# A change to a kernel

A Trainium2 kernel in raw Bass. Each change is traced through the code before it is run; then its result is given, and at the end why.

## The inputs

From the reference program:

~~~python
kernel_name = 'mk_gnn_preln_d4_gnn_r8_35d8ca'
~~~

The reference program's inputs, by name, type and shape:

~~~text
x: float32 [12500, 64]
src: int32 [212500]
dst: int32 [212500]
edge_attr_32: float32 [212500, 32]
L0_gnn_Wh: float32 [4, 64, 64]
L0_gnn_weight: float32 [256, 64]
L1_gnn_W: float32 [64, 128]
L1_gnn_b: float32 [64]
L2_gnn_W1: float32 [64, 128]
L2_gnn_as1: float32 [8, 16]
L2_gnn_ad1: float32 [8, 16]
L2_gnn_b1: float32 [128]
L2_gnn_W2: float32 [128, 128]
L2_gnn_as2: float32 [8, 16]
L2_gnn_ad2: float32 [8, 16]
L2_gnn_b2: float32 [128]
L2_gnn_W3: float32 [128, 64]
L2_gnn_as3: float32 [1, 64]
L2_gnn_ad3: float32 [1, 64]
L2_gnn_b3: float32 [64]
L2_gnn_Wp: float32 [64, 64]
L2_gnn_bp: float32 [64]
L3_gnn_u: float32 [64]
L3_gnn_W1a: float32 [96, 128]
L3_gnn_b1a: float32 [128]
L3_gnn_W1b: float32 [128, 128]
L3_gnn_b1b: float32 [128]
L3_gnn_W1c: float32 [128, 64]
L3_gnn_b1c: float32 [64]
L3_gnn_W2a: float32 [129, 128]
L3_gnn_b2a: float32 [128]
L3_gnn_W2b: float32 [128, 64]
L3_gnn_b2b: float32 [64]
~~~

## The kernel

This version passes the check below. Parts that the changes do not touch are left out, as marked.

~~~python
from contextlib import ExitStack
import numpy as np
import concourse.bass as bass
from concourse import mybir
F32 = mybir.dt.float32
BF16 = mybir.dt.bfloat16
I32 = mybir.dt.int32
ALU = mybir.AluOpType
ACT = mybir.ActivationFunctionType
AX = mybir.AxisListType
P = 128
N = 12500
# ... lines 13 to 16 left out
NP = NT * P
GT = 16
# ... lines 19 to 30 left out
QT = 4
QUADS = GT // QT
# ... lines 33 to 39 left out
CHUNKS = [slice(t, t + CHUNK) for t in range(0, NT, CHUNK)]
# ... lines 41 to 46 left out
class Tally:
    def __init__(self, ph, name, per_turn=0, inc=1, ahead=0):
        self.sem, self.per_turn, self.inc, self.ahead = ph.sem(name), per_turn, inc, ahead
    def at(self, it, n):
        return it * (self.per_turn * self.inc) + (n * self.inc + self.ahead)
# ... lines 52 to 67 left out
    def sem(self, name):
        s = self.nc.alloc_semaphore(f"{self.name}_{name}")
        self.sems.append(s)
        return s
# ... lines 72 to 111 left out
def arrived(gathered, it, k):
    buf, turn = k % len(G4), k // len(G4)
    missing = GT - REAL[buf] if isinstance(it, int) and it + turn == TURNS - 1 else 0
    return gathered[buf].at(it, 1 + turn) - 16 * missing
# ... lines 116 to 136 left out
class Kernel:
# ... lines 138 to 172 left out
        ph = Phase(self.nc, "const")
# ... lines 174 to 193 left out
        ph.run(gpsimd=gpsimd, vector=vector)
# ... lines 195 to 258 left out
    def first_pass(self, table, out, last):
        ph = Phase(self.nc, "e0")
        U = len(G4) * QUADS
# ... lines 262 to 271 left out
        gathered = [Tally(ph, f"gathered{k}", 1, 16 * GT) for k in G4]
# ... lines 273 to 278 left out
        turns = ph.sem("turns")
# ... lines 280 to 345 left out
        def at(q):
            return q // QUADS, slice((q % QUADS) * QT, (q % QUADS + 1) * QT)
        def buf(k):
            return k % len(G4)
        def stepped(e, *parts):
            far = max(reach for reach, part in parts)
            def step(it, s, end=None):
                for reach, part in parts:
                    if s + reach >= 0 and (end is None or s + reach < end):
                        part(e, it, s + reach)
            for s in range(-far, 0):
                step(0, s)
            with e.Fori(0, TURNS - 1) as it:
                for s in range(U):
                    step(it, s)
            for s in range(U):
                step(TURNS - 1, s, U)
        def sync(e):
# ... lines 364 to 383 left out
            with e.Fori(0, TURNS - 1) as it:
                for k in G4:
# ... lines 386 to 388 left out
                    e.wait_ge(gathered[k].sem, gathered[k].at(it, 1))
# ... lines 390 to 409 left out
            for k in G4:
                e.wait_ge(split.sem, split.at(TURNS - 1, k + 1))
                e.wait_ge(keyed.sem, keyed.at(TURNS - 1, k + 1))
                e.wait_ge(gathered[k].sem, arrived(gathered, TURNS - 1, k))
# ... lines 414 to 418 left out
        def gpsimd(e):
# ... lines 420 to 427 left out
            def group(it, k, tiles):
                e.wait_ge(loaded[k].sem, loaded[k].at(it, 1))
                for t in range(tiles):
                    if t % QT == 0:
                        e.wait_ge(summed.sem, summed.at(it, (k + 1) * QUADS - U + t // QT))
                        e.sem_inc(turns, 1)
                    gather(e, got[k][:, t, :], table[:, :], rows[k][:, t, 1:2]).then_inc(gathered[k].sem, 16)
            with e.Fori(0, TURNS - 1) as it:
                for k in G4:
                    group(it, k, GT)
            for k in G4:
                group(TURNS - 1, k, REAL[k])
        def dve_split(e, it, k):
            e.wait_ge(loaded[buf(k)].sem, loaded[buf(k)].at(it, 1 + k // len(G4)))
            e.wait_ge(summed.sem, summed.at(it, (k + 1) * QUADS - U))
            e.tensor_copy(key[buf(k)][:, :], rows[buf(k)][:, :, 0]).then_inc(keyed.sem, 1)
            ends = rows[buf(k)][:, :, :].rearrange("p t c -> p c t")
# ... lines 445 to 461 left out
        def dve_equal(e, it, q):
# ... lines 463 to 468 left out
            e.tensor_tensor(equal[k % 2][:, tiles, :], ps_key[q % 2][:, :, :], over(key[buf(k)][:, tiles], P),
                            ALU.is_equal).then_inc(equaled.sem, 1)
        def vector(e):
# ... lines 472 to 480 left out
            stepped(e, (9, dve_hots), (5, dve_equal))
# ... lines 482 to 578 left out
        def scalar(e):
# ... lines 580 to 586 left out
            stepped(e, (10, act_hots), (5, act_halve), (0, act_copy))
# ... lines 588 to 590 left out
        def in_last_turn(it):
            return isinstance(it, int) and it == TURNS - 1
        def pe_spread(e, it, q):
# ... lines 594 to 597 left out
            for i in range(QT):
                t = tiles.start + i
                last_i = e.transpose(ps_key[q % 2][:, i, :], key[buf(k)][:, t:t + 1].to_broadcast([P, P]), self.ident[:, :])
# ... lines 601 to 623 left out
        def pe_sums(e, it, q):
            k, tiles = at(q)
            e.wait_ge(gathered[buf(k)].sem, arrived(gathered, it, k))
            e.wait_ge(equaled.sem, equaled.at(it, q + 1))
            e.wait_ge(copied.sem, copied.at(it, q - 1))
            for i in range(QT):
                t = tiles.start + i
                last_i = e.matmul(ps_sum[q % 2][:, i, 0:D], equal[k % 2][:, t, :], got[buf(k)][:, t, :], start=True, stop=True)
            last_i.then_inc(summed.sem, 1)
        def tensor(e):
# ... lines 634 to 637 left out
            stepped(e, (8, pe_counts), (5, pe_spread), (3, pe_nodes), (2, pe_offsets), (0, pe_sums))
        ph.run(sync=sync, gpsimd=gpsimd, vector=vector, scalar=scalar, tensor=tensor)
    def sort(self):
        ph = Phase(self.nc, "sort0")
# ... lines 642 to 661 left out
        U = 2 * GT
# ... lines 663 to 678 left out
        first, table0, ready, turns = (ph.sem(k) for k in ("first", "table0", "ready", "turns"))
# ... lines 680 to 692 left out
        def vector(e):
# ... lines 694 to 697 left out
            e.memset(one[:, :], 1.0).then_inc(ready, 1)
# ... lines 699 to 747 left out
        def tensor(e):
# ... lines 749 to 752 left out
            e.matmul(ps_table[:, 0:P], self.ident[:, :], self.start_pos[:, 0, :], start=True, stop=True).then_inc(first, 1)
# ... lines 754 to 774 left out
        def scalar(e):
            e.sem_inc(bc_seen.sem, bc_seen.ahead)
            e.sem_inc(hotted_t.sem, hotted_t.ahead)
            e.wait_ge(first, 1)
            e.activation(table[0][:, :], ps_table[:, 0:P], ACT.Copy).then_inc(table0, 1)
            e.wait_ge(table0, 1)
            e.sem_inc(tabled.sem, tabled.ahead)
            e.wait_ge(ready, 1)
# ... lines 783 to 801 left out
        def gpsimd(e):
# ... lines 803 to 805 left out
            with e.Fori(0, IT) as it:
                for k in B2:
                    e.wait_ge(filled.sem, filled.at(it, k + 1))
                    e.wait_ge(placed.sem, placed.at(it, k + 1))
                    e.sem_inc(turns, 1)
                    for t in range(GT):
                        if t and t % QT == 0:
                            e.wait_ge(look_read.sem, look_read.at(it, (k + 1) * GT + t - 2 * QT))
                            e.sem_inc(turns, 1)
                        scatter(e, self.pairs_d, dest[k][:, t:t + 1], pair[k][:, t, :]).then_inc(moved[k].sem, 16)
                        scatter(e, self.attr_d, dest[k][:, t:t + 1], attr[k][:, t, :]).then_inc(moved[k].sem, 16)
            for k in B2:
                e.wait_ge(moved[k].sem, moved[k].at(0, IT))
        ph.run(sync=sync, vector=vector, tensor=tensor, scalar=scalar, gpsimd=gpsimd, when=self.unsorted)
    def sort_rows(self):
        ph = Phase(self.nc, "sort1")
        n4 = len(G4)
        U = n4 * QUADS
        OCT = GT // 2
        source, equal_v, values_v = by_group(self.pairs_d), by_group(self.equal_d), by_group(self.values_q)
        raw = [ph.sb(f"raw{k}", [P, GT, 2], I32) for k in G4]
        part = [ph.sb(f"part{k}", [P, 2, GT], I32) for k in B2]
        num = [ph.sb(f"num{k}", [P, 3, GT]) for k in G4]
        equal = [ph.sb(f"equal{k}", [P, GT, P], BF16) for k in G4]
        value = [ph.sb(f"value{k}", [P, GT, 3 * D], BF16) for k in G4]
        rows = [ph.sb(f"rows{k}", [P, GT, 1 + D]) for k in G4]
        hot_hi = [self.feat[:, k * QT:(k + 1) * QT, 0:D].bitcast(BF16) for k in G4]
        hot_lo = [ph.sb(f"hot_lo{k}", [P, QT, P], BF16) for k in G4]
        hot_t = [ph.sb(f"hot_t{k}", [P, QT, P]) for k in G4]
        table = [ph.sb(f"table{k}", [P, P]) for k in G4]
        before = ph.sb("before", [P, QT, P])
        junk = [self.feat[:, k * QT:(k + 1) * QT, 0:D].bitcast(BF16) for k in range(2 * n4, 3 * n4)]
        junk_l = [ph.sb(f"junk_l{k}", [P, P]) for k in G4]
        rank, base = ([ph.sb(f"{name}{k}", [P, GT]) for k in G4] for name in ("rank", "base"))
        pos, dest = ([ph.sb(f"{name}{k}", [P, GT], I32) for k in G4] for name in ("pos", "dest"))
        tmp = [ph.sb(f"tmp{k}", [P, 2, GT], I32) for k in B2]
        one = ph.sb("one", [P, 1])
        dist, dist_h = ([self.feat[:, k * QT:(k + 1) * QT, 0:D].bitcast(BF16) for k in (first, first + 1)] for first in (n4, n4 + 2))
        middle = ph.sb("middle", [P, 1])
        ps_bc, ps_look = ([ph.ps(f"{name}{k}", [P, QT, P]) for k in B2] for name in ("ps_bc", "ps_look"))
        ps_table = ph.ps("ps_table", [P, BANK])
        ps_fill = ph.ps("ps_fill", [P, OCT, D])
        loaded = [Tally(ph, f"loaded{k}", 1, 16) for k in G4]
        brought = [Tally(ph, f"brought{k}", 1, 32) for k in G4]
        ints = Tally(ph, "ints", 2 * n4)
        split = Tally(ph, "split", n4, ahead=n4)
        bcast = Tally(ph, "bcast", U)
        bc_read = Tally(ph, "bc_read", U, ahead=2)
        bc_seen = Tally(ph, "bc_seen", U, ahead=2)
        hotted_t = Tally(ph, "hotted_t", U, ahead=2)
        dist_made = Tally(ph, "dist_made", U * QT)
        hotted_hi = Tally(ph, "hotted_hi", U)
        hotted_lo = Tally(ph, "hotted_lo", U)
        looked = Tally(ph, "looked", U, ahead=4)
        look_read = Tally(ph, "look_read", U, ahead=4)
        updated = Tally(ph, "updated", U, ahead=4)
        tabled = Tally(ph, "tabled", U, ahead=1)
        fills = Tally(ph, "fills", 2 * n4, ahead=2 * n4)
        carried = Tally(ph, "carried", 2 * n4, ahead=1)
        numbers = Tally(ph, "numbers", 5 * n4)
        placed = Tally(ph, "placed", n4)
        moved = [Tally(ph, f"moved{k}", 1, GT * 16, ahead=16) for k in G4]
        first, table0, ready, turns, tail_moved = (ph.sem(k) for k in ("first", "table0", "ready", "turns", "tail_moved"))
        spread = SpreadStarts(self, ph, 1, self.own_rows, self.values1, "own")
        TG = P // GT
        BLOCKS = NG // TG
        block_raw = [ph.sb(f"block_raw{k}", [P, TG, GT, 2], I32) for k in B2]
        block_key = [ph.sb(f"block_key{k}", [P, TG, GT]) for k in B2]
        block_line = [ph.sb(f"block_line{k}", [P, P]) for k in B2]
        block_link = [ph.sb(f"block_link{k}", [P, P], BF16) for k in B2]
        ahead_i, ahead_f = ph.sb("ahead_i", [P, BLOCKS], I32), ph.sb("ahead_f", [P, BLOCKS])
        block_key_made, block_up, block_down, block_linked, ahead_in, ahead_set, ahead_made = (
            ph.sem(k) for k in ("block_key_made", "block_up", "block_down", "block_linked", "ahead_in", "ahead_set", "ahead_made"))
        block_in, block_out = ([ph.sem(f"{name}{k}") for k in B2] for name in ("block_in", "block_out"))
        def at(q):
            k, i = divmod(q, QUADS)
            return k, range(i * QT, (i + 1) * QT)
        def stepped(e, *parts):
            far = max(reach for reach, part in parts)
            def step(it, s, end=None):
                for reach, part in parts:
                    if s + reach >= 0 and (end is None or s + reach < end):
                        part(e, it, s + reach)
            for s in range(-far, 0):
                step(0, s)
            with e.Fori(0, TURNS - 1) as it:
                for s in range(U):
                    step(it, s)
            for s in range(U):
                step(TURNS - 1, s, U)
        def block_load(e, b):
            e.dma_start(block_raw[b % 2][:, :, :, :].rearrange("p g t c -> p g (t c)"),
                        source[b * TG:(b + 1) * TG, :, :, :].rearrange("g p t c -> p g (t c)")).then_inc(block_in[b % 2], 16)
        def block_store(e, b):
            e.wait_ge(block_linked, 2 * (b + 1))
            e.dma_start(self.links_d[b * P:(b + 1) * P, :], block_link[b % 2][:, :]).then_inc(block_out[b % 2], 16)
        def block_numbers(e, b):
            e.wait_ge(block_in[b % 2], 16 * (b // 2 + 1))
            if b >= 2:
                e.wait_ge(block_up, b - 1)
            e.tensor_copy(block_key[b % 2][:, :, :], block_raw[b % 2][:, :, :, 0]).then_inc(block_key_made, 1)
        def block_turn(e, b):
            e.wait_ge(block_key_made, b + 1)
            if b >= 2:
                e.wait_ge(block_down, b - 1)
            e.transpose(ps_look[b % 2][:, 0, :], block_key[b % 2][:, :, :].rearrange("p g t -> p (g t)"), self.ident[:, :]).then_inc(block_up, 1)
        def block_copy(e, b):
            e.wait_ge(block_up, b + 1)
            if b >= 2:
                e.wait_ge(block_linked, 2 * (b - 1))
            e.activation(block_line[b % 2][:, :], ps_look[b % 2][:, 0, :], ACT.Copy).then_inc(block_down, 1)
        def block_links(e, b):
            e.wait_ge(block_down, b + 1)
            if b >= 2:
                e.wait_ge(block_out[b % 2], 16 * (b // 2))
            to, of = block_link[b % 2], block_line[b % 2]
            e.tensor_tensor(to[:, 1:P], of[:, 1:P], of[:, 0:P - 1], ALU.is_equal).then_inc(block_linked, 1)
            e.tensor_tensor(to[:, 0:1], of[:, 0:1], ahead_f[:, b:b + 1], ALU.is_equal).then_inc(block_linked, 1)
# ... lines 924 to 968 left out
        def dve_rank(e, it, q):
            k, tiles = at(q)
            e.wait_ge(bcast.sem, bcast.at(it, q + 1))
            e.wait_ge(bc_read.sem, bc_read.at(it, q))
            for t in tiles:
                n = t % QT + 1
                last = e.scalar_tensor_tensor(junk[n - 1][:, 0:n, :], ps_bc[q % 2][:, 0:n, :], num[k % n4][:, 2, t:t + 1],
                                              before[:, QT - n:QT, :], ALU.is_equal, ALU.mult, accum_out=rank[k % n4][:, t:t + 1])
            last.then_inc(bc_read.sem, 1)
        def dve_base(e, it, q):
            k, tiles = at(q)
            e.wait_ge(looked.sem, looked.at(it, q + 1))
            e.wait_ge(hotted_lo.sem, hotted_lo.at(it, q + 1))
            e.wait_ge(look_read.sem, look_read.at(it, q))
            for t in tiles:
                last = e.tensor_tensor_reduce(out=junk_l[t % QT][:, :], in0=ps_look[q % 2][:, t % QT, :], in1=hot_lo[q % 4][:, t % QT, :],
                                              scale=1.0, scalar=0.0, op0=ALU.mult, op1=ALU.add, accum_out=base[k][:, t:t + 1])
            last.then_inc(look_read.sem, 1)
            if q % QUADS == QUADS - 1:
                place(e, it, k)
        def place(e, it, k):
            d, p, (t0, t1) = dest[k][:, :], pos[k][:, :], (tmp[k % 2][:, 0], tmp[k % 2][:, 1])
            e.wait_ge(look_read.sem, look_read.at(it, (k + 1) * QUADS))
            e.wait_ge(moved[k].sem, moved[k].at(it, 0))
            e.tensor_tensor(p, base[k][:, :], rank[k][:, :], ALU.add).then_inc(numbers.sem, 1)
            e.tensor_copy(rows[k][:, :, 0], num[k][:, 2])
            e.wait_ge(numbers.sem, numbers.at(it, 5 * k + 1))
            e.tensor_scalar(d, p, 0x7FFFFFFF ^ (GROUP - 1), None, ALU.bitwise_and).then_inc(numbers.sem, 1)
            e.tensor_scalar(t0, p, P - 1, 4, ALU.bitwise_and, ALU.logical_shift_left).then_inc(numbers.sem, 1)
            e.tensor_scalar(t1, p, 7, GT - 1, ALU.logical_shift_right, ALU.bitwise_and).then_inc(numbers.sem, 1)
            e.wait_ge(numbers.sem, numbers.at(it, 5 * k + 4))
            e.tensor_tensor(d, d, t0, ALU.bitwise_or).then_inc(numbers.sem, 1)
            e.wait_ge(numbers.sem, numbers.at(it, 5 * k + 5))
            e.tensor_tensor(d, d, t1, ALU.bitwise_or).then_inc(placed.sem, 1)
        def vector(e):
            e.sem_inc(split.sem, split.ahead)
            e.sem_inc(bc_read.sem, bc_read.ahead)
            e.sem_inc(look_read.sem, look_read.ahead)
            e.memset(one[:, :], 1.0).then_inc(ready, 1)
            e.memset(before[:, 0:QT - 1, :], 1.0).then_inc(ready, 1)
            e.tensor_copy(before[:, QT - 1, :], self.below[:, :]).then_inc(ready, 1)
            e.tensor_scalar(middle[:, :], self.iota_part[:, :], -float(P), (1.0 - P) / 2, ALU.mult, ALU.add).then_inc(ready, 1)
            e.sem_inc(hotted_t.sem, hotted_t.ahead)
            e.wait_ge(ready, 4)
            e.memset(ahead_i[:, :], 0).then_inc(ahead_set, 1)
            e.wait_ge(ahead_in, 32)
            e.tensor_copy(ahead_f[:, :], ahead_i[:, :]).then_inc(ahead_made, 1)
            e.wait_ge(ahead_made, 1)
            for b in range(BLOCKS + 1):
                if b < BLOCKS:
                    block_numbers(e, b)
                if b:
                    block_links(e, b - 1)
            stepped(e, (4, next_numbered), (3, dve_hot), (2, dve_hot_t), (2, dve_rank), (0, dve_base))
            e.sem_inc(look_read.sem, QUADS)
        def pe_spread(e, it, q):
            k, tiles = at(q)
            e.wait_ge(split.sem, split.at(it, k + 1))
            e.wait_ge(bc_read.sem, bc_read.at(it, q - 1))
            e.wait_ge(bc_seen.sem, bc_seen.at(it, q - 1))
            for t in tiles:
                last = e.transpose(ps_bc[q % 2][:, t % QT, :], num[k % n4][:, 2, t:t + 1].to_broadcast([P, P]), self.ident[:, :])
            last.then_inc(bcast.sem, 1)
        def pe_update(e, it, q):
            e.wait_ge(tabled.sem, tabled.at(it, q))
            e.wait_ge(hotted_lo.sem, hotted_lo.at(it, q + 1))
            e.wait_ge(hotted_hi.sem, hotted_hi.at(it, q + 1))
            for i in range(QT):
                last = e.matmul(ps_table[:, 0:P], hot_hi[q % 4][:, i, :], hot_lo[q % 4][:, i, :], start=False, stop=True,
                                skip_group_check=True)
            last.then_inc(updated.sem, 1)
        def pe_look(e, it, q):
            e.wait_ge(tabled.sem, tabled.at(it, q))
            e.wait_ge(hotted_t.sem, hotted_t.at(it, q + 1))
            e.wait_ge(look_read.sem, look_read.at(it, q - 1))
            for i in range(QT):
                last = e.matmul(ps_look[q % 2][:, i, :], hot_t[q % 4][:, i, :], table[q % 4][:, :], start=True, stop=True)
            last.then_inc(looked.sem, 1)
        def pe_carry(e, it, q):
            o, odd = divmod(q, 2)
            if odd:
                k = o // 2
                e.wait_ge(brought[k].sem, brought[k].at(it, 1))
                e.wait_ge(carried.sem, carried.at(it, o))
                for i in range(OCT):
                    t = (o % 2) * OCT + i
                    for a in range(3):
                        last = e.matmul(ps_fill[:, i, :], equal[k][:, t, :], value[k][:, t, a * D:(a + 1) * D],
                                        start=a == 0, stop=a == 2)
                last.then_inc(fills.sem, 1)
        def tensor(e):
            e.sem_inc(looked.sem, looked.ahead)
            e.sem_inc(updated.sem, updated.ahead)
            e.sem_inc(fills.sem, fills.ahead)
            e.matmul(ps_table[:, 0:P], self.ident[:, :], self.start_pos[:, 1, :], start=True, stop=True).then_inc(first, 1)
            for b in range(BLOCKS):
                block_turn(e, b)
            e.wait_ge(block_down, BLOCKS)
            stepped(e, (3, pe_spread), (2, pe_update), (1, pe_look), (0, pe_carry))
        def act_hot(e, it, q):
            k, tiles = at(q)
            e.wait_ge(split.sem, split.at(it, k + 1))
            for t in tiles:
                e.activation(dist_h[q % 2][:, t % QT, :], self.iota_free[:, :], ACT.Abs, scale=-1.0,
                             bias=num[k % n4][:, 0, t:t + 1]).then_inc(dist_made.sem, 1)
            e.wait_ge(dist_made.sem, dist_made.at(it, (q + 1) * QT))
            e.wait_ge(updated.sem, updated.at(it, q - 3))
            e.activation(hot_hi[q % 4][:, :, :], dist_h[q % 2][:, :, :], ACT.Relu, scale=-1.0, bias=one[:, :]).then_inc(hotted_hi.sem, 1)
        def act_hot_t(e, it, q):
            e.wait_ge(bcast.sem, bcast.at(it, q + 1))
            e.wait_ge(hotted_t.sem, hotted_t.at(it, q - 1))
            e.activation(dist[q % 2][:, :, :], ps_bc[q % 2][:, :, :], ACT.Abs, bias=middle[:, :]).then_inc(bc_seen.sem, 1)
        def act_table(e, it, q):
            e.wait_ge(updated.sem, updated.at(it, q + 1))
            e.wait_ge(looked.sem, looked.at(it, q - 2))
            e.activation(table[(q + 1) % 4][:, :], ps_table[:, 0:P], ACT.Copy).then_inc(tabled.sem, 1)
        def act_carry(e, it, q):
            o, odd = divmod(q, 2)
            if odd:
                k, i = divmod(o, 2)
                e.wait_ge(fills.sem, fills.at(it, o + 1))
                if i == 0:
                    e.wait_ge(moved[k].sem, moved[k].at(it, 0))
                e.activation(rows[k][:, i * OCT:(i + 1) * OCT, 1:], ps_fill[:, :, :], ACT.Copy).then_inc(carried.sem, 1)
        def scalar(e):
            e.sem_inc(bc_seen.sem, bc_seen.ahead)
            e.sem_inc(carried.sem, carried.ahead)
            e.wait_ge(first, 1)
            e.activation(table[0][:, :], ps_table[:, 0:P], ACT.Copy).then_inc(table0, 1)
            e.wait_ge(table0, 1)
            e.sem_inc(tabled.sem, tabled.ahead)
            e.wait_ge(ready, 4)
            for b in range(BLOCKS):
                block_copy(e, b)
            stepped(e, (3, act_hot), (3, act_hot_t), (2, act_table), (0, act_carry))
        def gpsimd(e):
            for k in G4:
                e.dma_start(ph.prime(), self.ident[0:16, 0:1]).then_inc(moved[k].sem, 16)
            spread.gpsimd(e, lambda e, j: None)
            def group(it, k, tiles):
                e.wait_ge(placed.sem, placed.at(it, k + 1))
                e.wait_ge(carried.sem, carried.at(it, (k + 1) * 2))
                e.sem_inc(turns, 1)
                for t in range(tiles):
                    scatter(e, self.sorted_rows, dest[k][:, t:t + 1], rows[k][:, t, :]).then_inc(moved[k].sem, 16)
                if tiles < GT:
                    e.dma_start(by_group(self.sorted_rows)[it * n4 + k, :, tiles:, :], rows[k][:, tiles:, :]).then_inc(tail_moved, 16)
            with e.Fori(0, TURNS - 1) as it:
                for k in G4:
                    group(it, k, GT)
            for k in G4:
                group(TURNS - 1, k, REAL[k])
            for k in G4:
                e.wait_ge(moved[k].sem, moved[k].at(0, TURNS) - 16 * (GT - REAL[k]))
            e.wait_ge(tail_moved, 16 * sum(tiles < GT for tiles in REAL))
            spread.end(e)
        ph.run(sync=sync, vector=vector, tensor=tensor, scalar=scalar, gpsimd=gpsimd)
        self.own_kept.stack.close()
    def carried_pass(self, values, out, last):
        ph = Phase(self.nc, "e1")
        tiles_in = TileValues(self, ph, 1, self.table_p3, values)
        keys = TileKeys(self, ph, 1, by_group(self.sorted_rows), F32)
        group_f = ph.sb("group_f", [NG, GT])
        group_in, group_known = ph.sem("group_in"), ph.sem("group_known")
        n4 = len(G4)
        U = n4 * QUADS
        CUTS = 8
        rows_v, values_v, out_v = by_group(self.sorted_rows), by_group(values), by_group(out)
        ends_v = last.rearrange("a (g t) c -> g a t c", t=GT)
        rows = [ph.sb(f"rows{k}", [P, GT, 1 + D]) for k in G4]
        value = [ph.sb(f"value{k}", [P, GT, 3 * D], BF16) for k in G4]
        equal = [ph.sb(f"equal{k}", [P, QT, P], BF16) for k in range(U)]
        cut = [ph.sb(f"cut{k}", [P, 3, QT, D], BF16) for k in range(CUTS)]
        rest = [ph.sb(f"rest{k}", [P, QT, D]) for k in G4]
        outs = [ph.sb(f"outs{k}", [P, GT, D]) for k in G4]
        ps_key = [ph.ps(f"ps_key{k}", [P, QT, P]) for k in G4]
        ps_fill = [ph.ps(f"ps_fill{k}", [P, QT, P]) for k in B2]
        ps_sum = [ph.ps(f"ps_sum{k}", [P, QT, P]) for k in B2]
        loaded = [Tally(ph, f"loaded{k}", 1, 32) for k in G4]
        stored = [Tally(ph, f"stored{k}", 1, 48, ahead=48) for k in G4]
        spread = Tally(ph, "spread", U)
        equaled = Tally(ph, "equaled", U, ahead=n4)
        fills = Tally(ph, "fills", U, ahead=U)
        added = Tally(ph, "added", U, ahead=2)
        cut_1 = Tally(ph, "cut_1", U, ahead=U)
        relued = Tally(ph, "relued", U // 2)
        less_even = Tally(ph, "less_even", U // 2, ahead=U // 2)
        less_odd = Tally(ph, "less_odd", U // 2)
        cut_2 = Tally(ph, "cut_2", U)
        cut_3 = Tally(ph, "cut_3", U, ahead=n4)
        summed = Tally(ph, "summed", U, ahead=U)
        copied = Tally(ph, "copied", U, ahead=2)
        def place(q):
            k, i = divmod(q, QUADS)
            return k % n4, slice(i * QT, (i + 1) * QT), k // n4
        def stepped(e, *parts):
            def step(it, s, end=None):
                for reach, part in parts:
                    if s + reach >= 0 and (end is None or s + reach < end):
                        part(it, s + reach)
            for s in range(-max(reach for reach, part in parts), 0):
                step(0, s)
            with e.Fori(0, TURNS - 1) as it:
                for s in range(U):
                    step(it, s)
            for s in range(U):
                step(TURNS - 1, s, U)
# ... lines 1176 to 1202 left out
        def tensor(e):
# ... lines 1204 to 1230 left out
            stepped(e, (8, spread_keys), (6, spread_rows), (0, sums))
        def vector(e):
# ... lines 1233 to 1253 left out
            stepped(e, (3, even_rests), (5, add), (7, compare))
            keys.links(e)
        def scalar(e):
# ... lines 1257 to 1277 left out
            stepped(e, (2, second_part), (4, first_part), (0, copy_sums))
        def gpsimd(e):
# ... lines 1280 to 1290 left out
            stepped(e, (3, odd_rests), (1, third_part))
        ph.run(sync=sync, tensor=tensor, vector=vector, scalar=scalar, gpsimd=gpsimd)
    def gat_pass(self, name, table, out, last, values, heads, ch):
        ph = Phase(self.nc, name)
        n4 = len(G4)
        U = n4 * QUADS
# ... lines 1297 to 1312 left out
        gathered = [Tally(ph, f"gathered{k}", 1, 16 * GT) for k in G4]
# ... lines 1314 to 1317 left out
        turns = ph.sem("turns")
# ... lines 1319 to 1400 left out
        def buf(k):
            return k % len(G4)
        def at(q):
            return q // QUADS, slice((q % QUADS) * QT, (q % QUADS + 1) * QT)
        def quad(k, i):
# ... lines 1406 to 1408 left out
        def sync(e):
# ... lines 1410 to 1417 left out
            for k in G4:
                bring_value(bass.ds(k, 1), k)
                bring_equal(bass.ds(k, 1), k)
            e.wait_ge(fin_zero, 1)
            e.dma_start(chains[:, 0:N4], chain[0][0:1, :]).then_inc(chains_out, 16)
            e.wait_ge(padded, 6)
            for a in B2:
                e.dma_start(last[a, 0:N4, :], ends[a][1][0:N4, :]).then_inc(pads_out, 16)
            e.wait_ge(chains_out, 32)
            e.wait_ge(pads_out, 32)
            e.dma_start(chain[1][:, :], chains[0:1, TURNS * N4:(TURNS + 1) * N4].to_broadcast([P, N4])).then_inc(chain_in, 16)
            def bring_ends(it):
                for k in B2:
                    e.wait_ge(stored[k].sem, stored[k].at(it, 0))
                e.wait_ge(patched.sem, patched.at(it, 0))
                tiles = bass.ds(it * N4, N4)
                for a in B2:
                    e.dma_start(ends[a][0][0:N4, :], last[a, tiles, :]).then_inc(ends_in.sem, 16)
                e.dma_start(chain[0][:, :], chains[0:1, tiles].to_broadcast([P, N4])).then_inc(ends_in.sem, 16)
            def store_patch(it, b):
                e.wait_ge(merged.sem, merged.at(it, 2))
                e.dma_start(out[bass.ds(it * N4 + (EP - N4), N4), :], ends[0][b][0:N4, :]).then_inc(patched.sem, 16)
            with e.Fori(0, TURNS - 1) as it:
                bring_ends(it)
                for k in G4:
                    g = bass.ds(it * len(G4) + (len(G4) + k), 1)
                    e.wait_ge(value_up.sem, value_up.at(it, 2 * (k + 1)))
                    bring_value(g, k)
                    e.wait_ge(repeated.sem, repeated.at(it, k + 1))
                    e.wait_ge(gathered[k].sem, gathered[k].at(it, 1))
                    e.dma_start(rows[k][:, :, :], source[g, :, :, :].rearrange("g p t c -> (g p) t c")).then_inc(rows_in[k].sem, 16)
                    e.wait_ge(equaled.sem, equaled.at(it, (k + 1) * QUADS))
                    bring_equal(g, k)
                store_patch(it, 0)
            bring_ends(TURNS - 1)
            store_patch(TURNS - 1, 0)
            for k in G4:
                e.wait_ge(repeated.sem, repeated.at(TURNS - 1, k + 1))
                e.wait_ge(gathered[k].sem, arrived(gathered, TURNS - 1, k))
                e.dma_start(rows[k][:, :, :], source[k, :, :, :]).then_inc(again, 16)
            store_patch(TURNS, 1)
            e.wait_ge(patched.sem, patched.at(TURNS, 1))
            e.wait_ge(again, 4 * 16)
        def gpsimd(e):
            def group(it, k, tiles):
                e.wait_ge(rows_in[k].sem, rows_in[k].at(it, 1))
                for t in range(tiles):
                    if t % QT == 0:
                        e.wait_ge(summed.sem, summed.at(it, (k + 1) * QUADS - U + t // QT))
                        e.sem_inc(turns, 1)
                    gather(e, got[k][:, t, :], table[:, :], rows[k][:, t, 1:2]).then_inc(gathered[k].sem, 16)
            with e.Fori(0, TURNS - 1) as it:
                for k in G4:
                    group(it, k, GT)
            for k in G4:
                group(TURNS - 1, k, REAL[k])
        def pe_sum(e, it, q):
            k, tiles = at(q)
            e.wait_ge(message.sem, message.at(it, k + 1))
            e.wait_ge(equaled.sem, equaled.at(it, q + 1))
            e.wait_ge(copied.sem, copied.at(it, q - 1))
            for i in range(QT):
                t = tiles.start + i
                last_i = e.matmul(ps_sum[q % 2][:, i, 0:FG], equal[q % 4][:, i, :], got[k][:, t, :], start=True, stop=True)
            last_i.then_inc(summed.sem, 1)
        def last_turn(it):
            return isinstance(it, int) and it == TURNS - 1
        def free_out(e, it, k):
            e.wait_ge(stored[k % 2].sem, stored[k % 2].at(it, k // 2))
            if last_turn(it) and k >= 2:
                e.wait_ge(last_in[k % 2], 2 * 16)
        def act_copy(e, it, q):
            k, tiles = at(q)
            e.wait_ge(summed.sem, summed.at(it, q + 1))
            free_out(e, it, k)
            e.activation(outs[k % 2][:, tiles, 0:FG], ps_sum[q % 2][:, :, 0:FG], ACT.Copy).then_inc(copied.sem, 1)
            if q % QUADS == QUADS - 1:
                e.wait_ge(copied.sem, copied.at(it, q + 1))
                e.wait_ge(m_kept.sem, m_kept.at(it, k + 1))
                g = bass.ds(it * len(G4) + k, 1)
                e.dma_start(out_v[g, :, :, :].rearrange("g p t c -> (g p) t c"), outs[k % 2][:, :, :]).then_inc(stored[k % 2].sem, 16)
                if last_turn(it):
                    for a in B2:
                        e.dma_start(ends[a][1][k * GT:(k + 1) * GT, :], outs[k % 2][a * (P - 1):a * (P - 1) + 1, :, :]).then_inc(last_in[k % 2], 16)
                    e.sem_inc(stored[k % 2].sem, 2 * 16)
                    return
                for a in B2:
                    e.dma_start(ends_v[g, a, :, :], outs[k % 2][a * (P - 1):a * (P - 1) + 1, :, :]).then_inc(stored[k % 2].sem, 16)
        def scores_of(a):
            return a if heads == HEADS else a[:, ::HEADS]
        def values_up(e, it, new, some):
            n = 2 * new + (some is late)
            e.wait_ge(filled.sem, filled.at(it, n))
            for i in some:
                last_i = e.transpose(ps_value[0:W, i - some[0], :], scores_of(value[buf(new)][:, :, i]), self.ident[:, :])
            last_i.then_inc(value_up.sem, 1)
        def dve_fill(e, it, new, some):
            n = 2 * new + (some is late)
            e.wait_ge(value_up.sem, value_up.at(it, n + 1))
            for i in some:
                last_i = e.tensor_tensor_scan(fill[0:W, i, :], kin[0:W, :], ps_value[0:W, i - some[0], :], 0.0, ALU.mult, ALU.add)
            last_i.then_inc(filled.sem, 1)
        def dve_own_scores(e, it, new):
            k_t = key_t[new % 2]
            e.tensor_scalar(quotient[0:W, :], k_t[0:W, :], 1.0 / SPAN, -(SPAN // 2) / SPAN, ALU.mult, ALU.add).then_inc(grouped.sem, 1)
            e.wait_ge(grouped.sem, grouped.at(it, 4 * new + 1))
            e.tensor_scalar(quotient[0:W, :], quotient[0:W, :], ROUND, -ROUND, ALU.add, ALU.add).then_inc(grouped.sem, 1)
            e.wait_ge(grouped.sem, grouped.at(it, 4 * new + 2))
            e.tensor_tensor(kin[0:W, 1:P], quotient[0:W, 1:P], quotient[0:W, 0:P - 1], ALU.is_equal).then_inc(grouped.sem, 1)
            e.scalar_tensor_tensor(of_group[0:W, :], quotient[0:W, :], -float(SPAN), k_t[0:W, :], ALU.mult, ALU.add).then_inc(grouped.sem, 1)
            e.wait_ge(grouped.sem, grouped.at(it, 4 * new + 4))
            dve_fill(e, it, new, early)
            dve_fill(e, it, new, late)
            e.wait_ge(filled.sem, filled.at(it, 2 * new + 2))
            for i in range(SPAN):
                last_i = e.scalar_tensor_tensor(chosen[0:W, i, :], of_group[0:W, :], float(i), fill[0:W, i, :], ALU.is_equal, ALU.mult)
            last_i.then_inc(choices.sem, 1)
            e.wait_ge(choices.sem, choices.at(it, new + 1))
            e.reduce_sum(ends_score[new % 2][0:W, :], chosen[0:W, :, :].rearrange("p n e -> p e n"), axis=AX.X).then_inc(spread.sem, 1)
        def pe_stage(e, it, new, mid, old):
            def sums(i):
                if old is not None:
                    pe_sum(e, it, quad(old, i))
            if new is not None:
# ... lines 1542 to 1546 left out
                e.wait_ge(loaded[buf(new)].sem, loaded[buf(new)].at(it, 1 + new // n4))
# ... lines 1548 to 1563 left out
        def dve_stage(e, it, new, mid, old):
            if new is not None:
                e.wait_ge(rows_in[buf(new)].sem, rows_in[buf(new)].at(it, 1 + new // n4))
                e.wait_ge(key_up.sem, key_up.at(it, new - 1))
                e.tensor_copy(key_rep[new % 2][:, :, :], over(rows[buf(new)][:, :, 0], heads)).then_inc(repeated.sem, 1)
            if mid is not None:
                u, m, rows_mid = up[mid % 2], mask[mid % 2], got[buf(mid)]
                e.wait_ge(gathered[buf(mid)].sem, arrived(gathered, it, mid))
# ... lines 1572 to 1597 left out
        def act_equal(e, it, q):
            k, tiles = at(q)
            e.wait_ge(brought[buf(k)].sem, brought[buf(k)].at(it, 1 + k // n4))
            e.wait_ge(summed.sem, summed.at(it, q - 3))
            e.activation(equal[q % 4][:, :, :], equal_b[buf(k)][:, tiles, :], ACT.Copy).then_inc(equaled.sem, 1)
        def act_stage(e, it, new, mid, old):
            def copy_and_equal(i):
                if old is not None:
                    act_copy(e, it, quad(old, i))
                if (old if i < 2 else mid) is not None:
                    act_equal(e, it, quad(mid - 1 if old is None else old, i + 2))
# ... lines 1609 to 1614 left out
            if mid is not None:
# ... lines 1616 to 1619 left out
                e.activation(got[buf(mid)][:, :, HF:FG], by_tile(up[mid % 2][:, 3, 0:W]), ACT.Copy).then_inc(weighed.sem, 1)
# ... lines 1621 to 1795 left out
        ph.run(sync=sync, gpsimd=gpsimd, tensor=tensor, vector=vector, scalar=scalar)
    def attr_pass(self, name, table, out, weights, own_weights):
        ph = Phase(self.nc, name)
        n4, H, K = len(G4), 2 * D, D + DE
        U = n4 * QUADS
# ... lines 1801 to 1822 left out
        gathered = [Tally(ph, f"gathered{k}", 1, 16 * GT) for k in G4]
# ... lines 1824 to 1827 left out
        first = Tally(ph, "first", U, ahead=4)
# ... lines 1829 to 1834 left out
        turns = ph.sem("turns")
        def at(q):
            k, i = divmod(q, QUADS)
            return k, slice(i * QT, (i + 1) * QT)
        def flat(a):
            return a[:, :, :].rearrange("p t e -> p (t e)")
        def sync(e):
# ... lines 1842 to 1851 left out
            with e.Fori(0, TURNS - 1) as it:
                for k in G4:
                    g = bass.ds(it * n4 + (n4 + k), 1)
                    e.wait_ge(gathered[k].sem, gathered[k].at(it, 1))
# ... lines 1856 to 1861 left out
        def gpsimd(e):
            def group(it, k, tiles):
                e.wait_ge(loaded[k].sem, loaded[k].at(it, 1))
                for t in range(tiles):
                    if t % QT == 0:
                        e.wait_ge(turned.sem, turned.at(it, (k + 1) * QUADS - U + t // QT))
                        e.sem_inc(turns, 1)
                    gather(e, got[k][:, t, 0:D], table[:, :], rows[k][:, t, 1:2]).then_inc(gathered[k].sem, 16)
            with e.Fori(0, TURNS - 1) as it:
                for k in G4:
                    group(it, k, GT)
            for k in G4:
                group(TURNS - 1, k, REAL[k])
# ... lines 1875 to 1899 left out
        def pe_turn(e, it, q):
            k, tiles = at(q)
            e.wait_ge(gathered[k % n4].sem, arrived(gathered, it, k))
# ... lines 1903 to 1907 left out
        def pe_first(e, it, q):
            e.wait_ge(x_down.sem, x_down.at(it, q + 1))
            e.wait_ge(relued.sem, relued.at(it, q - 1))
            e.matmul(flat(ps_first[q % 2]), w_first[:, :], x_t[q % 4][0:K, :, :].rearrange("p t e -> p (t e)"),
                     start=True, stop=True).then_inc(first.sem, 1)
# ... lines 1913 to 1922 left out
        def dve_x(e, it, q):
            e.wait_ge(turned.sem, turned.at(it, q + 1))
            e.wait_ge(first.sem, first.at(it, q - 3))
# ... lines 1926 to 1938 left out
        def act_next_attrs(e, it, q):
            k, i = divmod(q, QUADS)
            if i == 2 and not (isinstance(it, int) and it == TURNS - 1 and k + 1 == n4):
                set_attrs(e, it, k + 1)
        def act_relu(e, it, q):
            e.wait_ge(first.sem, first.at(it, q + 1))
# ... lines 1945 to 1958 left out
        def stepped(e, *parts):
            far = max(reach for reach, part in parts)
            def step(it, s, end=None):
                for reach, part in parts:
                    if s + reach >= 0 and (end is None or s + reach < end):
                        part(e, it, s + reach)
            for s in range(-far, 0):
                step(0, s)
            with e.Fori(0, TURNS - 1) as it:
                for s in range(U):
                    step(it, s)
            for s in range(U):
                step(TURNS - 1, s, U)
        def tensor(e):
            e.sem_inc(turned.sem, turned.ahead)
            e.sem_inc(first.sem, first.ahead)
# ... lines 1975 to 1986 left out
            stepped(e, (6, pe_turn), (4, pe_first), (2, pe_second), (0, pe_back))
        def vector(e):
# ... lines 1989 to 2000 left out
            stepped(e, (6, dve_x), (1, dve_sum))
            e.wait_ge(x_biased, 1)
        def scalar(e):
# ... lines 2004 to 2011 left out
            stepped(e, (6, act_next_attrs), (4, act_relu), (2, act_message), (0, act_copy))
            for k in B2:
                e.wait_ge(stored[k].sem, stored[k].at(0, NG // 2))
        ph.run(sync=sync, gpsimd=gpsimd, tensor=tensor, vector=vector, scalar=scalar)
    def finish_sums(self, name, s, out, last, FO, heads=0):
        HF = FO - 2 * heads
        ph = Phase(self.nc, name)
# ... lines 2019 to 2162 left out
        ph.run(sync=sync, gpsimd=gpsimd if heads else None, tensor=tensor, vector=vector, scalar=scalar)
    def block0(self):
        ins = self.ins
        table0 = self.dram("table0", (NP, D))
# ... lines 2167 to 2175 left out
        ph = Phase(self.nc, "b0a")
# ... lines 2177 to 2193 left out
        def turn(j, v):
            first = CHUNKS[j].start // 2 + QT * v
            return 2 * j + v, slice(first, min(first + QT, CHUNKS[j].stop // 2))
# ... lines 2197 to 2223 left out
        def tensor(e):
            e.wait_ge(wh_in, 32)
            for j in range(n_chunks):
                norm.ready(e, j)
# ... lines 2228 to 2302 left out
        ph.run(sync=sync, gpsimd=gpsimd, tensor=tensor, vector=vector, scalar=scalar)
        ph = Phase(self.nc, "b0b")
# ... lines 2305 to 2367 left out
        def sync(e):
            for a in B2:
                e.dma_start(wo[upper_lower(a), :, :], ins["L0_gnn_weight"].rearrange("(h d) e -> d h e", h=H0)).then_inc(wo_in, 16)
            for j, ts in enumerate(CHUNKS):
                e.wait_ge(summed, 2 * -(-ts.stop // 4))
                e.dma_start(nodes(table0)[:, ts, :], y[:, ts, :]).then_inc(y_out, 16)
            e.wait_ge(y_out, n_chunks * 16)
        ph.run(sync=sync, gpsimd=gpsimd, tensor=tensor, vector=vector, scalar=scalar)
# ... lines 2376 to 2379 left out
        self.first_pass(table0, out, last)
        self.finish_sums("f0", 0, out, last, D)
        self.close0_open1(out)
    def close0_open1(self, out):
# ... lines 2384 to 2387 left out
        ph = Phase(self.nc, "b0c")
# ... lines 2389 to 2398 left out
        lin = ChunkLinear(self, ph, "lin", self.feat[:, :, 0:D], w[:, :, :].rearrange("i a o -> i (a o)"), 2 * D, 11, norm.ready)
# ... lines 2400 to 2446 left out
        def vector(e):
            e.wait_ge(w_in, 48)
            def join(j):
                ts = CHUNKS[j]
                collect.ready(e, ts)
# ... lines 2452 to 2461 left out
        def scalar(e):
            for j in range(len(CHUNKS) + 1):
                if j < len(CHUNKS):
                    collect.ready(e, CHUNKS[j])
# ... lines 2466 to 2470 left out
        ph.run(sync=sync, gpsimd=gpsimd, tensor=tensor, vector=vector, scalar=scalar)
    def block1(self):
# ... lines 2473 to 2479 left out
        ph = Phase(self.nc, "b1c")
# ... lines 2481 to 2487 left out
        lin2 = ChunkLinear(self, ph, "lin2", agg, w2[:, :], D, 2, lambda e, j: collect.ready(e, CHUNKS[j]))
        opened = GatOpen(self, ph, 1, HEADS, CH, D, lambda j: hid[j % 2][:, :, :], norm.ready, ring=2)
# ... lines 2490 to 2493 left out
        def gpsimd(e):
            collect.gpsimd(e)
            groups.ready(e)
# ... lines 2497 to 2520 left out
        ph.run(sync=sync, gpsimd=gpsimd, tensor=tensor, vector=vector, scalar=scalar)
# ... lines 2522 to 2528 left out
    def gat_next(self, n, heads, ch, tables, out, next_heads, next_ch, after=None):
# ... lines 2530 to 2532 left out
        ph = Phase(self.nc, f"g{n}c")
# ... lines 2534 to 2559 left out
        def scalar(e):
            for j in range(n_chunks + 1):
# ... lines 2562 to 2565 left out
                if j < n_chunks:
                    close.ready(e, j)
                    elu.scalar(e, self.feat[:, CHUNKS[j], 0:HF], close.part[:, :, :])
        ph.run(sync=sync, gpsimd=gpsimd, tensor=tensor, vector=vector, scalar=scalar)
        return opened.table, opened.own
    def block23(self):
# ... lines 2572 to 2574 left out
        for n, heads, ch, after in ((1, HEADS, CH, None), (2, 1, D, ins["L2_gnn_Wp"])):
# ... lines 2576 to 2590 left out
        ph = Phase(self.nc, "g3c")
# ... lines 2592 to 2602 left out
        def sync(e):
# ... lines 2604 to 2619 left out
            for j, ts in enumerate(CHUNKS):
                if j + close.ring < n_chunks:
                    close.sync_rows(e, j + close.ring)
                norm.ready(e, j)
# ... lines 2624 to 2650 left out
        def scalar(e):
            for j in range(n_chunks):
                close.scalar(e, j)
                close.ready(e, j)
# ... lines 2655 to 2658 left out
        ph.run(sync=sync, gpsimd=close.collect.gpsimd, tensor=tensor, vector=vector, scalar=scalar)
        out = self.sums[2]
        self.attr_pass("e3", table, out, (w_first, bias_a, w_mid, bias_b), (w_own, w_right, w_left, w_c_t, w_join, bias_e))
        ph = Phase(self.nc, "b3c")
# ... lines 2663 to 2666 left out
        lin_m = ChunkLinear(self, ph, "lin_m", agg[:, :, :], w_join[:, :], H, 1, lambda e, j: collect.ready(e, CHUNKS[j]))
# ... lines 2668 to 2689 left out
        ph.run(sync=sync, gpsimd=collect.gpsimd, tensor=tensor, vector=vector, scalar=scalar)
        kept.stack.close()
class Linear:
    def __init__(self, kn, ph, src, weight, cols, steps, ready=None):
        self.src, self.weight, self.cols, self.steps, self.ready, self.ident = src, weight, cols, steps, ready, kn.ident
# ... lines 2695 to 2700 left out
    def tensor(self, e):
        def turn(b):
            ts = self.batches[b]
            if self.ready:
                self.ready(e, ts)
# ... lines 2706 to 2737 left out
class ChunkLinear:
    def __init__(self, kn, ph, name, src, weight, cols, steps, ready, bufs=(2, 2), keep=None, keep_as=ACT.Copy):
        self.keep_as = keep_as
        self.src, self.weight, self.steps, self.ready, self.ident = src, weight, steps, ready, kn.ident
# ... lines 2742 to 2755 left out
    def tensor(self, e, j):
# ... lines 2757 to 2763 left out
        self.ready(e, j)
# ... lines 2765 to 2806 left out
class LayerNormChunk:
    def __init__(self, kn, ph, h=None):
# ... lines 2809 to 2849 left out
    def ready(self, e, j):
# ... lines 2851 to 2877 left out
class Elu:
    def __init__(self, ph):
        self.rectified, self.exped, self.done = (ph.sem(f"elu_{k}") for k in ("rectified", "exped", "done"))
        self.calls, self.turns = Count(), Count()
    def scalar(self, e, a, tmp):
        n = self.turns(1)
# ... lines 2884 to 2891 left out
class Merge:
    def __init__(self, ph, n, heads, ch):
# ... lines 2894 to 2897 left out
        self.c, self.calls, self.turns = Count(), Count(), Count()
    def vector(self, e, to, acc, s, m, rows_in=None):
# ... lines 2900 to 2923 left out
    def scalar(self, e):
        n = self.turns(1)
# ... lines 2926 to 2928 left out
class GatClose:
    def __init__(self, kn, ph, heads, ch, table, own, out, bias_row, ring=2):
# ... lines 2931 to 2960 left out
    def vector(self, e, j):
# ... lines 2962 to 2973 left out
        self.collect.ready(e, ts)
# ... lines 2975 to 2995 left out
    def ready(self, e, j):
# ... lines 2997 to 3000 left out
class Collect:
    def __init__(self, kn, ph, to, s, out, rows=None):
        self.to, self.end_row, self.out = to, kn.end_row[:, s, :] if rows is None else rows, out
# ... lines 3004 to 3008 left out
    def ready(self, e, ts):
# ... lines 3010 to 3012 left out
    def __init__(self, kn, ph, s, rows, values, name="rows"):
# ... lines 3014 to 3034 left out
class GroupTables:
# ... lines 3036 to 3055 left out
    def ready(self, e):
        e.wait_ge(self.made, 2)
class TileValues:
    def __init__(self, kn, ph, s, table, values, keys=None):
# ... lines 3060 to 3071 left out
        self.to, self.table, self.ints = kn.links[:, s, :], table, dt is I32
# ... lines 3073 to 3090 left out
class GatOpen:
    def __init__(self, kn, ph, n, heads, ch, K, hid, ready, ring=None, after=None):
        self.kn, self.ins, self.n, self.heads, self.HF, self.K, self.hid, self.ring, self.after = kn, kn.ins, n, heads, heads * ch, K, hid, ring, after
# ... lines 3094 to 3104 left out
        self.lin = ChunkLinear(kn, ph, "open", kn.feat[:, :, 0:K], self.w[:, :], FO, 2, ready)
# ... lines 3106 to 3118 left out
    def sync_store(self, e, j):
        ts = CHUNKS[j]
        self.ready(e, j)
# ... lines 3122 to 3132 left out
    def gpsimd(self, e):
        self.starts.gpsimd(e, self.ready)
# ... lines 3135 to 3173 left out
    def ready(self, e, j):
# ... lines 3175 to 3218 left out
~~~

## The check

Each version is built for the chip and then run in the instruction-level simulator with its race detector on. The run must end, and the outputs must be finite and agree with the reference within bounds. A version can fail by a data race, a semaphore race, a deadlock, NaN or inf, wrong values, a read of memory that it has not written, or a refusal by the build. The simulator fills memory that was never written with NaN and refuses most reads of bytes that still belong to an earlier tile.

## Change 1, to the kernel above

~~~diff
--- before.py
+++ after.py
@@ -1471,6 +1471,11 @@
                     group(it, k, GT)
             for k in G4:
                 group(TURNS - 1, k, REAL[k])
+        def in_step(e, it, k, quad, i):
+            if not isinstance(it, int):
+                group, tile = (k + 1, GT - QT + i) if quad == 0 else (k + 2, (quad - 1) * QT + i)
+                g = gathered[buf(group)]
+                e.wait_ge(g.sem, g.at(it, group // n4) + 16 * (tile + 1))
         def pe_sum(e, it, q):
             k, tiles = at(q)
             e.wait_ge(message.sem, message.at(it, k + 1))
@@ -1478,6 +1483,7 @@
             e.wait_ge(copied.sem, copied.at(it, q - 1))
             for i in range(QT):
                 t = tiles.start + i
+                in_step(e, it, k, q % QUADS, i)
                 last_i = e.matmul(ps_sum[q % 2][:, i, 0:FG], equal[q % 4][:, i, :], got[k][:, t, :], start=True, stop=True)
             last_i.then_inc(summed.sem, 1)
         def last_turn(it):
~~~

### Trace

1. The diff has two hunks, both in `gat_pass`. Hunk one adds `in_step(e, it, k, quad, i)`, which only acts when `it` is a loop register. It picks a group and tile and waits on `gathered[buf(group)]` for `g.at(it, group // n4) + 16 * (tile + 1)`. Hunk two calls it in `pe_sum` before each of the four matmuls of a quad. No buffer, bank or shape changes; the only semaphores touched are `gathered0..3`, now read by the tensor queue.

2. Names. Inside `in_step`, the parameter `quad` shadows the helper `quad(k, i)`, but only as an integer in arithmetic. The local `group` does not touch gpsimd's `group`. `gathered`, `buf` and `n4` exist in `gat_pass`. The names resolve.

3. Values. `gathered` is `Tally(..., 1, 16 * GT)`, so a turn adds 256. With four buffers, `it`=0, k=0, quad 0 gives group 1, tiles 12 to 15: waits 208, 224, 240, 256 on `gathered1`. Quad 1 gives group 2, tiles 0 to 3: 16, 32, 48, 64 on `gathered2`. Quad 3 gives group 2, tiles 8 to 11: 144 to 192. At k=3, quad 0 looks at group 4, buffer 0: 256+208 up to 256+256.

4. Could the tensor queue wait for a gather that waits for the tensor queue? The gather's gate is `summed.at(it, (k + 1) * QUADS - U + t // QT)`. In absolute groups, group G quad j needs 4(G-3)+j quads summed. When group g sums quad 0, the target G=g+1, j=3 needs 4(g-2)+3, below the 4g already summed. For quads 1 to 3, G=g+2, j=quad-1 needs 4(g-1)+quad-1, at most 4g-2. That loop closes.

5. Could it wait for rows not yet loaded? Rows of group g+2 come from the sync step of group g-2, after `value_up`, `repeated` and `gathered` of that group, and after `equaled` of group g-3. Those belong to groups older than the one being summed. At a turn's start sync also passes `store_patch` and `bring_ends`, which need `merged` of the turn before and `stored.at(it, 0)`; the lines that raise `merged` are left out. No cycle shows in the printed lines.

6. The last register turn, `it` = TURNS-2, looks into turn TURNS-1: groups 4 and 5, buffers 0 and 1. There gpsimd issues only `REAL[k]` gathers, while `in_step` makes no subtraction like `arrived`. If `REAL[0]` were below 16, or `REAL[1]` below 12, the wait could never be met. `REAL` is left out, so this remains possible, and late in the pass.

7. What does each wait mean on its semaphore? The writer is `gather(e, got[k][:, t, :], ...).then_inc(gathered[k].sem, 16)`, sixteen DMAs of one group on one semaphore. Within a quad, four gathers go out with no wait between them; the gate before the next quad is on `summed`, not on completion of earlier gathers. By step 4 that gate is already open for several quads, so many gathers of group 2 may be in flight.

8. Trip `it`=0, k=0, quad 1, i=0: wait 16 on `gathered2`. Gather 0 may have posted 12 of its increments and gather 1 four; the sum is 16 with neither complete. The Trainium skill's DMA page says this of DMAs sharing a semaphore: engine completions of a later transfer can fill the count of an earlier one, and an intermediate value does not tell which bytes landed. For i=1, 32 can likewise be met by parts of gathers 0, 1 and 2. Only 256 per group is unambiguous.

9. Do older waits avoid this? `arrived` asks for the full turn, less 16 per missing tile, thus every gather issued. Sync asks for `gathered[k].at(it, 1)`, also whole. `chains_out` 32 and `pads_out` 32 are totals as well. No printed wait on `gathered` falls between 0 and the full group.

10. Does the ambiguity damage data? The matmul reads `got[k]` of the current group, already guarded by `message`, which follows the full gather wait in `dve_stage`. The added waits guard no read, so values stay right and no new data race arises. The semaphore ambiguity does not depend on a read: the wait itself can be met by different increments.

11. Weighing: the partial waits on `gathered` start in the first register turn, on every schedule with gathers in flight; the possible hang of step 6 comes only near the end. The forecast is a semaphore race reported at an early partial wait, with the hang second and a pass possible if the detector treats one queue's gathers as ordered.

Verdict before the run: it fails with a semaphore race (chance of passing: 17 in 100).

### Result

The version failed with a semaphore race.

~~~text
SemaphoreRace: PE (I-17717) waits for semaphore $110 eg1_gathered1 >= 208, which can be met by Pool (I-16721) (incremented it to 16), Pool (I-16724) (incremented it to 32), Pool (I-16727) (incremented it to 48), Pool (I-16730) (incremented it to 64), Pool (I-16737) (incremented it to 80), Pool (I-16740) (incremented it to 96), Pool (I-16743) (incremented it to 112), Pool (I-16746) (incremented it to 128), Pool (I-16753) (incremented it to 144), Pool (I-16756) (incremented it to 160), Pool (I-16759) (incremented it to 176), Pool (I-16762) (incremented it to 192), Pool (I-16769) (incremented it to 208) and also by Pool (I-16730) (incremented it to 64), Pool (I-16737) (incremented it to 80), Pool (I-16740) (incremented it to 96), Pool (I-16743) (incremented it to 112), Pool (I-16746) (incremented it to 128), Pool (I-16753) (incremented it to 144), Pool (I-16756) (incremented it to 160), Poo
~~~

## Trying a fix

Step 8 found it: the PE wait `eg1_gathered1 >= 208` counts 13 of 16 Pool gathers, and the cut message already shows a set starting at 64. Each gather must follow its predecessor's completion, keeping every tile wait; step 6's unmet count needs a cap by `REAL`.

~~~diff
--- before.py
+++ after.py
@@ -1463,7 +1463,9 @@
                 e.wait_ge(rows_in[k].sem, rows_in[k].at(it, 1))
                 for t in range(tiles):
+                    if t:
+                        e.wait_ge(gathered[k].sem, gathered[k].at(it, 0) + 16 * t)
                     if t % QT == 0:
                         e.wait_ge(summed.sem, summed.at(it, (k + 1) * QUADS - U + t // QT))
-                        e.sem_inc(turns, 1)
+                    e.sem_inc(turns, 1)
                     gather(e, got[k][:, t, :], table[:, :], rows[k][:, t, 1:2]).then_inc(gathered[k].sem, 16)
             with e.Fori(0, TURNS - 1) as it:
@@ -1476,5 +1478,6 @@
                 group, tile = (k + 1, GT - QT + i) if quad == 0 else (k + 2, (quad - 1) * QT + i)
                 g = gathered[buf(group)]
-                e.wait_ge(g.sem, g.at(it, group // n4) + 16 * (tile + 1))
+                count = min(tile + 1, REAL[buf(group)]) if group >= n4 else tile + 1
+                e.wait_ge(g.sem, g.at(it, group // n4) + 16 * count)
         def pe_sum(e, it, q):
             k, tiles = at(q)
~~~

Pool now issues tile `t` only after `16 * t` of its group has arrived, so every increment beyond a PE count is ordered after the counted ones. The cap keeps waits into the last turn within what is issued. Pool waits only on its own earlier gathers, which adds no cycle. The risk is a cycle through the left-out stages, or a left-out reader of `turns`, which now rises per tile; both seem unlikely. Chance of passing: 84 in 100.

The patched version passed the check.

The pass confirms that with each gather of a group waiting for the one before, the tile waits raise no race and the run ends; no chip ran it. The patch cures the fault but adds more order than needed: the overlap of gathers within a group is given up. "step 6's unmet count" is a guess at the left-out `REAL`. The cap and the per-tile `sem_inc` were not tested alone.

## Why change 1 failed

The message names two sets of increments that can meet the same wait. The rule behind it is that the increments that meet a wait must be a fixed set. One that the wait did not count is safe when it is ordered after the wait, or after the increments that were counted. The Trainium skill's DMA page gives the ground: engines finish independently, and transfers in flight on one semaphore can fill each other's count.

Before the change, the printed waits on `gathered` asked for every gather issued for the group, so no choice of increments was open.

On a chip the count would be just as ambiguous, but the added wait guards no read. `pe_sum` reads `got` behind `message`, whose increment is left out, and `dve_stage` waits for `arrived`. An early release would likely cost only the pacing, so for this race only the checker objects (not run).

The trace in hindsight. The forecast was right. Steps 7 and 8 decided it. Step 3 had already computed the reported wait; step 8 worked its example on the 16 of `gathered2` instead, by the same mechanism.

Step 10 rested on the left-out line that increments `message`, and step 5 on the left-out increments of `merged`; the patched version keeps the waits of `in_step` and ends, so no cycle through those lines showed. Step 6's hang depends on the unprinted `REAL`. No run settles it: the failing run stopped earlier, and the patched version caps the count. The failing run does settle that the detector does not treat these gathers as completing in issue order.

To carry over. When a wait is added on a semaphore that several DMAs in flight increment, check that every increment which the wait does not count is ordered after the wait, or after the increments that it counts. A value below the total that falls at the end of a whole DMA's increment is sound where that holds, as in the patched version. Where it does not hold, different sets of completions can meet the value, even when the wait serves only for pacing.
